# A change to a kernel

A Trainium2 kernel in raw Bass. Each change is traced through the code before it is run; then its result is given, and at the end why.

## The inputs

From the reference program:

~~~python
kernel_name = 'mk_flamingo_gated_d1_seqx_r4_356c52'
~~~

The reference program's inputs, by name, type and shape:

~~~text
x: float32 [32, 128, 512]
ctx_2048: float32 [32, 128, 512]
g_xattn: float32 [1]
g_ffn: float32 [1]
L0_xattn_q_w: float32 [512, 512]
L0_xattn_q_b: float32 [512]
L0_xattn_k_w: float32 [512, 512]
L0_xattn_k_b: float32 [512]
L0_xattn_v_w: float32 [512, 512]
L0_xattn_v_b: float32 [512]
L0_xattn_k_img_w: float32 [512, 512]
L0_xattn_k_img_b: float32 [512]
L0_xattn_v_img_w: float32 [512, 512]
L0_xattn_v_img_b: float32 [512]
L0_xattn_o_w: float32 [512, 512]
L0_xattn_o_b: float32 [512]
L0_xattn_norm_q_w: float32 [512]
L0_xattn_norm_k_w: float32 [512]
L0_xattn_norm_k_img_w: float32 [512]
L0_ffn_W_fc: float32 [2048, 512]
L0_ffn_W_proj: float32 [512, 2048]
~~~

## The kernel

This version passes the check below. Parts that the changes do not touch are left out, as marked.

~~~python
from contextlib import ExitStack
import concourse.bass as bass
from concourse import mybir
F32 = mybir.dt.float32
F16 = mybir.dt.float16
BF16 = mybir.dt.bfloat16
ALU = mybir.AluOpType
ACT = mybir.ActivationFunctionType
AX = mybir.AxisListType
P = 128
LN_EPS = 1e-5
QK_EPS = 1e-6
# ... lines 13 to 25 left out
def gated_cross_attention_kernel(nc, x, ctx_t, gains, wq_t, wk_t, wv_t, wo_t, q_b, k_b, o_b, norm_q, norm_k, v_b,
                                 w_fc_t, w_proj_t, out):
    NT = x.shape[0]
    D = x.shape[2]
    C = D // P
    HID = w_fc_t.shape[2]
    M = HID // P
    HD = 32
    H = D // HD
    J = 4
    NG = NT // J
    R = 2 * P
# ... lines 38 to 50 stand in the diff
            return stack.enter_context(nc.sbuf_tensor(name, shape, dt))
        def sem(name):
            return stack.enter_context(nc.semaphore(name))
        def sems(name, n):
            return [sem(f"{name}{i}") for i in range(n)]
        score_ps = [stack.enter_context(nc.psum_tensor(f"score_ps{i}", [P, 512], F32)) for i in range(4)]
        k_ps, q_ps, v_ps, o_ps = score_ps
        up_pair = stack.enter_context(nc.psum_tensor("up_pair", [P, 1024], F32))
        up_ps, up_b = up_pair[:, 0:512], up_pair[:, 512:1024]
        mix_ps, tr_a = (stack.enter_context(nc.psum_tensor(n, [P, 512], F32)) for n in ("mix_ps", "tr_a"))
        mt_ps = tr_a[:, 0:P]
        fc_ps = mix_ps[:, 512 - 8 * NU:512]
        pv_ps = [bank[:, 0:8 * (HD + 1)].rearrange("p (b u d) -> p b u d", b=2, d=HD + 1) for bank in (mix_ps, tr_a)]
# ... lines 64 to 69 left out
        top_pick = sb("top_pick", [P, 4, P], F16)
# ... lines 71 to 73 left out
        group_mean = sb("group_mean", [P, P], BF16)
# ... lines 75 to 95 left out
        fc_top = sb("fc_top", [P, 1])
# ... lines 97 to 121 left out
        q_raw = sb("q_raw", [P, D])
        k_raw = sb("k_raw", [P, D])
        square_out = sb("square_out", [P, D], BF16)
        q_ss = sb("q_ss", [P, 1])
        k_ss = sb("k_ss", [P, 1])
# ... lines 127 to 129 left out
        k_rms = sb("k_rms", [P, 1])
        k_weighted = sb("k_weighted", [P, D])
        q_rows = sb("q_rows", [P, 2, D], F16)
        k_rows = sb("k_rows", [P, 2, D], F16)
        qt = sb("qt", [P, 2, D], F16)
# ... lines 135 to 140 stand in the diff
        m_near = sb("m_near", [P, P], F16)
        m_sb = sb("m_sb", [P, P], F16)
        p_inv = sb("p_inv", [P, H])
        p_hi = [sb(f"p_hi{i}", [P, 512], F16) for i in range(4)]
        p_lo = [sb(f"p_lo{i}", [P, 512], F16) for i in range(4)]
# ... lines 146 to 156 left out
        ft = [sb(f"ft{i}", [P, 2 * C, R], F16) for i in range(2)]
# ... lines 158 to 160 left out
        h_ms = sb("h_ms", [P, 2])
        h_rms = sb("h_rms", [P, 2])
        h_gain = sb("h_gain", [P, 2])
        out_sb = [sb(f"out_sb{i}", [P, D]) for i in range(2)]
        big = sb("big", [P, 4 * C * 512])
# ... lines 166 to 172 stand in the diff
        consts_ready = sem("consts_ready")
        zeros_ready, ident_ready = sem("zeros_ready"), sem("ident_ready")
        small_in = sem("small_in")
        stage_in = sems("stage_in", 4)
        w_top_part, w_top_spread, w_top_ready, w_scale_ready, w_hi_ready = (
# ... lines 178 to 186 left out
        fc_top_part, fc_top_spread, fc_top_ready, ffn_consts = (
            sem(n) for n in ("fc_top_part", "fc_top_spread", "fc_top_ready", "ffn_consts"))
# ... lines 189 to 194 left out
        ctx_part_ready, ctx_spread, ctx_top_ready, ctx_step_ready, ctx_scale_ready, chi_ready, clo_ready = (
            sem(n) for n in ("ctx_part_ready", "ctx_spread", "ctx_top_ready", "ctx_step_ready", "ctx_scale_ready",
                             "chi_ready", "clo_ready"))
        q_done, k_done, v_done, o_done = (sem(n) for n in ("q_done", "k_done", "v_done", "o_done"))
        qraw_ready, kraw_ready, qss_ready, kss_ready = (
            sem(n) for n in ("qraw_ready", "kraw_ready", "qss_ready", "kss_ready"))
# ... lines 201 to 206 left out
        top_ready, mrows_ready, mt_done, mnear_ready, mt_ready, st_done = (
            sem(n) for n in ("top_ready", "mrows_ready", "mt_done", "mnear_ready", "mt_ready", "st_done"))
        attn_set = sem("attn_set")
# ... lines 210 to 218 left out
        hms_ready, hrms_ready, hgain_ready = (sem(n) for n in ("hms_ready", "hrms_ready", "hgain_ready"))
        hss_done = sem("hss_done")
        down_done, out_ready = (sem(n) for n in ("down_done", "out_ready"))
# ... lines 222 to 238 left out
        def _(sp):
# ... lines 240 to 244 left out
            def load_ternary(b):
# ... lines 246 to 274 left out
            def store(t, i):
                sp.wait_ge(out_ready, t + 1)
                sp.dma_start(out[bass.ds(t, 1), :, :], out_sb[i % 2][:, :]).then_inc(out_free[i % 2], 16)
# ... lines 278 to 286 left out
            load_ternary(0)
            load_ternary(1)
            load_tile(2, 2)
            transpose_q(0)
            transpose_k(0)
            load_ternary(2)
            transpose_x(1)
            for t in range(NT):
# ... lines 295 to 315 stand in the diff
            for i in range(LAG):
                store(NT - LAG + i, i)
            for i in range(2):
                sp.wait_ge(out_free[i], 16 * (NT // 2 + 1))
        @block.tensor
        def _(pe):
            def transpose4(dst, src, done):
                for c in range(C):
                    last = nc.tensor.transpose(dst[:, c * P:(c + 1) * P], src[:, c * P:(c + 1) * P], ident[:, :])
                last.then_inc(done, 1)
            def project(dst, hi, lo, w, done):
                for c in range(C):
# ... lines 328 to 330 left out
                    last = nc.tensor.matmul(dst[:, :], lo[:, col], w_hi[w][:, c, :], start=False, stop=(c == C - 1))
# ... lines 332 to 343 left out
            def ffn_up(g, j, f, dst, banks=2):
# ... lines 345 to 356 left out
            def ffn_down(t, blocks, dst):
                i = t // 2 % 2
                for m in blocks:
                    if t % 2 == 0 and m % 2 == 0:
                        pe.wait_ge(hlo_ready, UP * (t - t % 2) + m // 2 + 1)
                    if t == 0:
                        pe.wait_ge(tern_ready, (NU + m) // 2 + 1)
# ... lines 364 to 368 left out
            def square_sums(t):
                pe.wait_ge(hsum_ready, 2 * UP * (t // 2 + 1))
                pe.wait_ge(relu_ready, UP * (t + 2))
                for i in range(2):
                    nc.tensor.matmul(up_ps[:, i:i + 1], hh_sum[:, i * P:(i + 1) * P], ones_col[:, :], start=True,
                                     stop=True).then_inc(hss_done, 1)
# ... lines 375 to 377 left out
            def ternary_pair(p):
# ... lines 379 to 387 left out
            def ternary_half(n):
                pe.wait_ge(abs_ready, n // 2 + 1)
                pe.wait_ge(tscale_ready, n)
                group_sum(n, up_b)
            def scores(t):
                pe.wait_ge(qt_in, 16 * t + 16)
                pe.wait_ge(kt_in, 16 * t + 16)
                pe.wait_ge(qraw_ready, t + 1)
                pe.wait_ge(kraw_ready, t + 1)
# ... lines 397 to 406 left out
            def tops_t(t):
# ... lines 408 to 411 left out
                if not last_slot(t):
                    pe.wait_ge(ctx_top_ready, t + 2)
                nc.tensor.transpose(mt_ps, m_rows[:, :], ident[:, :]).then_inc(mt_done, 1)
            def scores_t(t):
                pe.wait_ge(mt_ready, t + 1)
                if t == 0:
                    pe.wait_ge(attn_set, 6)
# ... lines 419 to 429 left out
            def values(t):
# ... lines 431 to 440 left out
            def project_out(t):
                if t == 0:
                    pe.wait_ge(w_lo_ready[3], 1)
                pe.wait_ge(plo_ready, 4 * t + 4)
                pe.wait_ge(alo_ready, t + 1)
                project(o_ps, at_hi, at_lo, 3, o_done)
            def spread_weight(s, dst):
                pe.wait_ge(w_top_part, s + 1)
                if s == 0:
                    pe.wait_ge(ctx_top_ready, 1)
# ... lines 451 to 453 left out
            def constant_row():
                pe.wait_ge(vb_ready, 1)
                pe.wait_ge(stage_in[3], 16)
                for c in range(C):
                    last = nc.tensor.matmul(tr_a[:, :], vb_wide[:, c, :], stage[3][:, c * D:(c + 1) * D], start=(c == 0),
                                            stop=(c == C - 1))
                last.then_inc(wov_done, 1)
            def next_keys(t):
                pe.wait_ge(plo_ready, 4 * t + 1)
                pe.wait_ge(clo_ready, t + 2)
                project(k_ps, ct_hi, ct_lo, 1, k_done)
            def next_queries(t):
                pe.wait_ge(plo_ready, 4 * t + 2)
                pe.wait_ge(xt_in, 16 * t + 16)
                project(q_ps, xt_hi, xt_lo, 0, q_done)
            def next_values(t):
                pe.wait_ge(plo_ready, 4 * t + 3)
                project(v_ps, ct_hi, ct_lo, 2, v_done)
            def attention_rows(t):
                pe.wait_ge(attn_ready, 2 * t + 2)
                transpose4(tr_a, attn, at_done)
# ... lines 475 to 539 stand in the diff
                scores(t)
                ffn_down(t - LAG, range(4, 12), mix_ps)
                tops_t(t)
                ffn_down(t - LAG, range(12, 14), mix_ps)
                if t % 2 == 0:
# ... lines 545 to 551 stand in the diff
                    next_keys(t)
                else:
                    pe.wait_ge(plo_ready, 4 * t + 1)
                    ffn_down(NT - LAG, range(0, 4), k_ps)
                if t % 2 == 0:
                    need(pe, hms_ready, pairs_before(g, j))
                ffn_up(g, j, 1, up_ps)
                if more:
                    next_queries(t)
                else:
                    ffn_down(NT - LAG, range(4, 8), k_ps)
                pe.wait_ge(mt_ready, t + 1)
                pe.wait_ge(out_ready, t - LAG + 1)
                values(t)
                ffn_up(g, j, 2, up_b)
                attention_rows(t)
# ... lines 568 to 572 left out
                if t + 2 < NT:
                    next_context(t)
                ffn_up(g, j, 3, up_ps)
                if more:
                    ffn_down(t + 1 - LAG, range(0, 4), mix_ps)
# ... lines 578 to 586 left out
            project_first(k_ps, ct_hi, chi_ready, ct_lo, clo_ready, 1, k_done)
            constant_row()
            project_first(v_ps, ct_hi, chi_ready, ct_lo, clo_ready, 2, v_done)
            spread_weight(3, up_ps)
# ... lines 591 to 601 stand in the diff
            square_sums(NT - LAG)
            ffn_down(NT - 3, range(8, 16), tr_a)
            pe.wait_ge(out_ready, NT - 3)
            for j in range(2):
                for f in range(UP):
                    ffn_up(NG, j, f, score_ps[f], 4)
            ffn_down(NT - 2, range(0, 16), mix_ps)
            square_sums(NT - 2)
            pe.wait_ge(out_ready, NT - 2)
            ffn_down(NT - 1, range(0, 16), tr_a)
        @block.scalar
        def _(act):
# ... lines 614 to 618 left out
            def x_hi(t):
                act.wait_ge(xn_ready, t + 1)
                need(act, xt_in, 16 * (t - 1))
                copy_hi(x_rows[:, 0, :], xn[:, :], xhi_ready)
            def q_hi(t):
                act.wait_ge(qrms_ready, t + 1)
                need(act, qt_in, 16 * t)
                nc.scalar.activation(q_rows[:, 0, :], q_raw[:, :], ACT.Identity, scale=q_rms[:, :]).then_inc(qhi_ready, 1)
            def k_hi(t):
                act.wait_ge(kw_ready, t + 1)
                act.wait_ge(krms_ready, t + 1)
                need(act, kt_in, 16 * t)
                nc.scalar.activation(k_rows[:, 0, :], k_weighted[:, :], ACT.Identity,
                                     scale=k_rms[:, :]).then_inc(khi_ready, 1)
            def context_hi(t, par):
                act.wait_ge(ctx_scale_ready, t + 1)
                need(act, v_done, t)
                nc.scalar.activation(ct_hi[:, :], ctx_sb[par][:, :], ACT.Identity,
                                     scale=ctx_scale[:, :]).then_inc(chi_ready, 1)
            def square_sum(t, raw, raw_ready, total, done, other, others):
                act.wait_ge(raw_ready, t + 1)
                need(act, done, t)
                need(act, other, others)
                nc.scalar.activation(square_out[:, :], raw[:, :], ACT.Square,
                                     accum_out=total[:, :]).then_inc(done, 1)
            def v_hi_of(t):
                act.wait_ge(v_done, t + 1)
                need(act, pv_done, 4 * t)
                copy_hi(v_hi[:, :, 0:HD], v_ps[:, :].rearrange("p (h d) -> p h d", d=HD), vhi_ready, V_SCALE)
            def relu(g, j, f, src):
# ... lines 649 to 653 left out
            def halves(g, j, f):
# ... lines 655 to 660 left out
            def squares(g, j, f):
# ... lines 662 to 672 left out
            def ternary_abs(p):
# ... lines 674 to 678 left out
            def ternary_sign(p):
                nc.scalar.activation(ternary_place(p), ternary_source(p), ACT.Sign).then_inc(sign_ready, 1)
            def ternary(p):
                if p < NU:
                    ternary_abs(p)
                    ternary_sign(p)
            def raw_scale(p):
                act.wait_ge(gsum_done, 2 * p + 2)
                need(act, tsigned_ready, p - TD + 1)
                copy_hi(t_scale[p % TD][:, :], up_pair[:, :], raw_ready)
            def normed_hi(t):
                act.wait_ge(x1n_ready, t + 1)
                need(act, ft_in, 16 * t)
                copy_hi(x1_rows[:, 0, :], x1n[:, :], fhi_ready)
            def top_pairs(t):
                if t == 0:
                    act.wait_ge(attn_set, 6)
                act.wait_ge(top_ready, 4 * t + 4)
# ... lines 697 to 699 left out
            def tops(t):
                act.wait_ge(mt_done, t + 1)
                need(act, st_done, t)
                nc.scalar.activation(m_near[:, :], mt_ps, ACT.Identity, scale=top_sign[:, :]).then_inc(mnear_ready, 1)
# ... lines 704 to 719 left out
            def softmax(t):
                for b in range(4):
                    exps(t, b)
                    probs_hi(t, b)
            def attention_hi(t):
                act.wait_ge(at_done, t + 1)
# ... lines 726 to 794 stand in the diff
                normed_hi(t - 1)
                if more:
                    context_hi(t + 1, (t + 1) % 2)
                top_pairs(t)
                tops(t)
                softmax(t)
                relu(g, j, 0, up_b)
                if more:
                    square_sum(t + 1, k_raw, kraw_ready, k_ss, kss_ready, qss_ready, t + 1)
                halves(g, j, 0)
                relu(g, j, 1, up_ps)
                if more:
                    k_hi(t + 1)
                    square_sum(t + 1, q_raw, qraw_ready, q_ss, qss_ready, kss_ready, t + 2)
                squares(g, j, 0)
                halves(g, j, 1)
# ... lines 811 to 821 left out
                relu(g, j, 3, up_ps)
                halves(g, j, 3)
                squares(g, j, 3)
            for s in range(3):
# ... lines 826 to 830 left out
                if s == 1:
                    context_hi(0, 0)
            square_sum(0, q_raw, qraw_ready, q_ss, qss_ready, kss_ready, 0)
            weight_sum(3)
            q_hi(0)
            square_sum(0, k_raw, kraw_ready, k_ss, kss_ready, qss_ready, 1)
            k_hi(0)
            v_hi_of(0)
# ... lines 839 to 852 stand in the diff
                for f in range(UP):
                    relu(NG, j, f, score_ps[f])
                    halves(NG, j, f)
                    squares(NG, j, f)
        @block.vector
        def _(dve):
# ... lines 859 to 880 left out
            def context_top(t, spread=tr_a):
                dve.wait_ge(ctx_spread, t + 1)
                need(dve, ctx_step_ready, 3 * t)
                nc.vector.tensor_reduce(ctx_top[:, :], spread[:, 0:P], AX.X, ALU.max).then_inc(ctx_top_ready, 1)
            def output_scale(par, top):
                return nc.vector.tensor_scalar(o_unscale[par][:, :], top[:, :], TINY, o_unscale0[:, :], ALU.max, ALU.mult)
            def context_scale(t, par):
                dve.wait_ge(ctx_top_ready, t + 1)
# ... lines 889 to 904 left out
            def x_lo(t):
                need(dve, xt_in, 16 * (t - 1))
                sub_lo(x_rows[:, 1, :], xn[:, :], x_rows[:, 0, :], xhi_ready, t + 1, xlo_ready)
            def q_lo(t):
                dve.wait_ge(qhi_ready, t + 1)
                need(dve, qt_in, 16 * t)
                nc.vector.scalar_tensor_tensor(out=q_rows[:, 1, :], in0=q_raw[:, :], scalar=q_rms[:, :],
                                               in1=q_rows[:, 0, :], op0=ALU.mult, op1=ALU.subtract).then_inc(qlo_ready, 1)
            def k_lo(t):
                dve.wait_ge(khi_ready, t + 1)
                need(dve, kt_in, 16 * t)
                nc.vector.scalar_tensor_tensor(out=k_rows[:, 1, :], in0=k_weighted[:, :], scalar=k_rms[:, :],
                                               in1=k_rows[:, 0, :], op0=ALU.mult, op1=ALU.subtract).then_inc(klo_ready, 1)
            def context_lo(t, par):
# ... lines 919 to 923 left out
            def q_out(t):
                dve.wait_ge(q_done, t + 1)
                need(dve, qlo_ready, t)
                nc.vector.scalar_tensor_tensor(out=q_raw[:, :], in0=q_ps[:, :], scalar=q_unscale[:, :], in1=qb_sb[:, :],
                                               op0=ALU.mult, op1=ALU.add).then_inc(qraw_ready, 1)
            def k_out(t):
                dve.wait_ge(k_done, t + 1)
                need(dve, klo_ready, t)
                nc.vector.scalar_tensor_tensor(out=k_raw[:, :], in0=k_ps[:, :], scalar=k_unscale[:, :], in1=kb_sb[:, :],
                                               op0=ALU.mult, op1=ALU.add).then_inc(kraw_ready, 1)
            def v_lo_of(t):
# ... lines 935 to 939 left out
            def ffn_out(g, j, src):
                dve.wait_ge(down_done, J * g + j - LAG + 1)
                dve.wait_ge(hgain_ready, pairs_before(g, j))
                dve.wait_ge(out_free[j % 2], 16 * (2 * g - 1 + j // 2))
                nc.vector.scalar_tensor_tensor(out=out_sb[j % 2][:, :], in0=src[:, :], scalar=h_gain[:, j % 2:j % 2 + 1],
                                               in1=x1[j][:, :], op0=ALU.mult, op1=ALU.add).then_inc(out_ready, 1)
            def hidden_mean_square(g, j):
                n = pairs_before(g, j)
                dve.wait_ge(hss_done, 2 * n)
                nc.vector.tensor_scalar(h_ms[:, :], up_ps[:, 0:2], ms_scale[:, :], FFN_EPS, ALU.mult,
                                        ALU.add).then_inc(hms_ready, 1)
# ... lines 951 to 956 left out
            def ternary_clip(p):
                dve.wait_ge(raw_ready, p + 1)
                nc.vector.tensor_scalar(t_scale[p % TD][:, :], t_scale[p % TD][:, :], TERNARY_CLIP, None,
                                        ALU.max).then_inc(tscale_ready, 2)
                ternary_mask(p)
            def ternary_half(n):
# ... lines 963 to 969 left out
            def ternary_signed(p):
                dve.wait_ge(sign_ready, p + 1)
                dve.wait_ge(tscale_ready, 2 * p + 2)
                nc.vector.tensor_tensor(ternary_place(p), ternary_place(p), t_scale[p % TD][:, :], ALU.mult).then_inc(tsigned_ready, 1)
            def ternary_final(p):
                dve.wait_ge(tsigned_ready, p + 1)
                dve.wait_ge(tmask_ready, p + 1)
                nc.vector.tensor_tensor(ternary_place(p), ternary_place(p), abs_w[p % TABS][:, :], ALU.mult).then_inc(tern_ready, 1)
            def normed_lo(t):
                need(dve, ft_in, 16 * t)
                sub_lo(x1_rows[:, 1, :], x1n[:, :], x1_rows[:, 0, :], fhi_ready, t + 1, flo_ready)
            def score_top(t, b):
# ... lines 982 to 984 left out
                if t == 0 and b == 0:
                    dve.wait_ge(attn_set, 7)
                nc.vector.tensor_reduce(m_rows[:, HD * b:HD * b + 4], score_ps[b][:, :].rearrange("p (u k) -> p u k", k=P),
                                        AX.X, ALU.max).then_inc(top_ready, 1)
            def tops_t(t):
                dve.wait_ge(mnear_ready, t + 1)
                need(dve, st_done, t)
                nc.vector.scalar_tensor_tensor(out=m_sb[:, :], in0=mt_ps, scalar=top_part[:, :], in1=m_near[:, :],
                                               op0=ALU.mult, op1=ALU.subtract).then_inc(mt_ready, 1)
            def probs_lo(t, b):
                need(dve, pv_done, 4 * t + b - 3)
                sub_lo(p_lo[b][:, :], score_ps[b][:, :], p_hi[b][:, :], phi_ready, 4 * t + b + 1, plo_ready)
            def x1_out(t, j):
                dve.wait_ge(o_done, t + 1)
                dve.wait_ge(xb_ready, t + 1)
                nc.vector.scalar_tensor_tensor(out=x1[j][:, :], in0=o_ps[:, :], scalar=o_unscale[j % 2][:, :], in1=xb[:, :],
                                               op0=ALU.mult, op1=ALU.add).then_inc(x1_ready, 1)
            def x1_stats(t, j):
                dve.wait_ge(x1_ready, t + 1)
                need(dve, x1n_ready, t)
                row_stats(x1[j][:, :], ln2_raw, ln2_mv, ln2_in, ln2_ready, t)
            def attention(t, i):
# ... lines 1007 to 1023 left out
            def weight_scale(s, spread):
                dve.wait_ge(w_top_spread, s + 1)
                nc.vector.tensor_reduce(w_top_all[:, s:s + 1], spread[:, 0:P], AX.X, ALU.max).then_inc(w_top_ready, 1)
# ... lines 1027 to 1031 left out
            def weight_lo(s):
# ... lines 1033 to 1049 left out
            def next_rows(t):
                x_stats(t, t % 4, t // J + 1)
            def next_context(t):
                context_max(t, t % 2, t // 2 + 1)
            def ffn_scales():
                dve.wait_ge(fc_top_spread, 1)
                nc.vector.tensor_reduce(fc_top_all[:, :], up_ps[:, 0:P], AX.X, ALU.max).then_inc(fc_top_ready, 1)
# ... lines 1057 to 1062 left out
                chain(nc.vector.tensor_scalar(ms_scale[:, :], tmp_c[:, 0:1], 1.0 / HID, None, ALU.mult))
                nc.vector.tensor_tensor(out_gain[:, :], h_unscale[:, :], gain[:, 1:2], ALU.mult).then_inc(ffn_consts, 1)
            def attention_lo(t):
                need(dve, o_done, t)
                sub_lo(at_lo[:, :], tr_a[:, :], at_hi[:, :], ahi_ready, t + 1, alo_ready)
# ... lines 1068 to 1168 stand in the diff
                score_tops(t)
                normed_lo(t - 1)
                tops_t(t)
                if more:
                    context_lo(t + 1, (t + 1) % 2)
                if t % 2 == 0:
                    hidden_mean_square(g, j)
                probs_lo(t, 0)
                ffn_out(g, j, mix_ps)
                probs_lo(t, 1)
                probs_lo(t, 2)
                probs_lo(t, 3)
                if more:
                    k_out(t + 1)
                if t + 2 < NT:
                    next_rows(t + 2)
# ... lines 1185 to 1204 left out
            for r in range(0, P, GROUP):
                nc.vector.memset(group_mean[r:r + GROUP, r:r + GROUP], 0.5 / GROUP).then_inc(consts_ready, 1)
# ... lines 1207 to 1216 left out
            nc.vector.tensor_scalar(top_part[:, :], top_is_lo[:, :], 1.0 / TOP_SCALE, None, ALU.mult).then_inc(attn_set, 1)
            nc.vector.tensor_scalar(top_sign[:, :], top_is_lo[:, :], 2.0 / TOP_SCALE, -1.0 / TOP_SCALE, ALU.mult,
                                    ALU.add).then_inc(attn_set, 1)
            nc.vector.tensor_scalar(top_pick[:, :, :], top_rows[:, :].unsqueeze(2).to_broadcast([P, 4, P]), -TOP_SCALE, None,
                                    ALU.mult).then_inc(attn_set, 1)
            nc.vector.memset(log_p[:, :], LOG_P_SCALE).then_inc(attn_set, 1)
            nc.vector.memset(v_hi[:, :, HD:HD + 1], 1.0).then_inc(attn_set, 1)
            nc.vector.memset(v_lo[:, :, HD:HD + 1], 0.0).then_inc(attn_set, 1)
            nc.vector.memset(m_rows[:, :], 0.0).then_inc(attn_set, 1)
# ... lines 1226 to 1245 left out
            chain(nc.vector.tensor_reduce(qk_top[:, :], qk_norm[:, :], AX.X, ALU.max, apply_absolute_value=True))
# ... lines 1247 to 1250 left out
            q_lo(0)
# ... lines 1252 to 1255 left out
            weight_scale(3, up_ps)
            k_lo(0)
            constant_row()
            v_lo_of(0)
            context_top(1, up_ps[:, P:2 * P])
# ... lines 1261 to 1271 stand in the diff
            ffn_out(NG, 0, k_ps)
            ffn_out(NG, 1, tr_a)
            hidden_mean_square(NG, 2)
            ffn_out(NG, 2, mix_ps)
            ffn_out(NG, 3, tr_a)
        @block.gpsimd
        def _(pool):
# ... lines 1279 to 1305 left out
            def k_weight(t):
                if t == 0:
                    pool.wait_ge(qkn_ready, 1)
                pool.wait_ge(kraw_ready, t + 1)
                need(pool, klo_ready, t)
                nc.gpsimd.tensor_tensor(k_weighted[:, :], k_raw[:, :], qk_norm[:, :], ALU.mult).then_inc(kw_ready, 1)
# ... lines 1312 to 1323 left out
            def hidden_sum(g, j, f):
# ... lines 1325 to 1327 left out
                pool.wait_ge(hh_ready, piece(J * g + j, f) + 1)
                need(pool, hsum_ready, 2 * UP * pairs_before(g, j) + n - 1)
                nc.gpsimd.tensor_tensor(hh_sum[:, :], hh_sum[:, :], hh_sb[f % 2][:, :], ALU.add).then_inc(hsum_ready, 1)
                if n == 2 * UP - 1:
                    pool.wait_ge(hsum_ready, 2 * UP * pairs_before(g, j) + n)
                    nc.gpsimd.tensor_tensor(hh_sum[:, 0:R], hh_sum[:, 0:R], hh_sum[:, R:2 * R], ALU.add).then_inc(hsum_ready, 1)
            def hidden_gain(g, j):
                n = pairs_before(g, j)
                t = J * g + j
                pool.wait_ge(hms_ready, n)
# ... lines 1338 to 1348 left out
            def slot(t):
                g, j = t // J, t % J
                more, first, up, down = not last_slot(t), t == 0, t >= 2, t >= J
                if not first:
                    x1_norm(t - 1, (t - 1) % J)
                if t > 2:
# ... lines 1355 to 1360 stand in the diff
                if more:
                    k_weight(t + 1)
                    k_rms_of(t + 1)
                if up:
# ... lines 1365 to 1369 left out
                if t + 2 < NT:
# ... lines 1371 to 1435 left out
~~~

## The check

Each version is built for the chip and then run in the instruction-level simulator with its race detector on. The run must end, and the outputs must be finite and agree with the reference within bounds. A version can fail by a data race, a semaphore race, a deadlock, NaN or inf, wrong values, a read of memory that it has not written, or a refusal by the build. The simulator fills memory that was never written with NaN and refuses most reads of bytes that still belong to an earlier tile.

## Change 1, to the kernel above

~~~diff
--- before.py
+++ after.py
@@ -38,13 +38,11 @@
     UP = 4
     LAG = 4
     NU = HID * D // (P * 512)
-    PAIRS = (4, 4, 4, 4)
-    FIRST = (0, 4, 8, 12)
-    RAW = FIRST[2]
-    TD = 2
+    RAW = NU // 2
+    TD = 3
     TABS = 4
     TAHEAD = 3
-    assert C == 4 and M == 4 * UP and H == 16 and NT % J == 0 and sum(PAIRS) == NU
+    assert C == 4 and M == 4 * UP and H == 16 and NT % J == 0
     stack = ExitStack()
     with stack:
         def sb(name, shape, dt=F32):
@@ -135,6 +133,7 @@
         kt = sb("kt", [P, 2, D], F16)
         qt_hi, qt_lo = qt[:, 0, :], qt[:, 1, :]
         kt_hi, kt_lo = kt[:, 0, :], kt[:, 1, :]
+        warm_rows = top_pick[:, :, :].rearrange("p u k -> p (u k)")[:, 0:384]
         v_hi = sb("v_hi", [P, H, HD + 1], F16)
         v_lo = sb("v_lo", [P, H, HD + 1], F16)
         m_rows = sb("m_rows", [P, P])
@@ -166,7 +165,7 @@
         stage = [big[:, s * 2048:(s + 1) * 2048] for s in range(4)]
         ht_hi, ht_lo = ([big[:, o + 4096 * i:o + 4096 * i + 2048].bitcast(F16) for i in range(2)] for o in (0, 2048))
         abs_w = [sb(f"abs_w{i}", [P, 1024], BF16) for i in range(TABS)]
-        t_scale = [sb(f"t_scale{i}", [P, 1024], BF16) for i in range(TD)]
+        t_scale = [sb(f"t_scale{i}", [P, 1024], BF16) for i in range(2)] + [out_sb[1][:, :].bitcast(BF16)]
         vb_wide = x1[0][:, :].rearrange("p (c k) -> p c k", c=C)
         ob_in = x1[1]
         nk_in = x1[2]
@@ -295,21 +294,22 @@
                 if t > 0:
                     transpose_x1(t - 1)
                 if t == 2:
-                    load_ternary(6)
+                    load_ternary(5)
+                if t == 3:
+                    load_ternary(7)
                 if t + 3 < NT:
                     load_tile(t + 3, (t + 3) % 4)
                 if t == 0:
                     load_ternary(3)
                 if t == 1:
                     load_ternary(4)
-                    load_ternary(5)
-                if t == 2:
-                    load_ternary(7)
                 if t >= LAG:
                     store(t - LAG, t % LAG)
                 if t + 1 < NT:
                     transpose_k(t + 1)
                     transpose_q(t + 1)
+                if t == 2:
+                    load_ternary(6)
                 if t + 2 < NT:
                     transpose_x(t + 2)
             transpose_x1(NT - 1)
@@ -475,65 +475,104 @@
             def next_context(t):
                 pe.wait_ge(ctx_part_ready, t + 3)
                 spread(tr_a, ctx_part[:, :], ctx_spread, ident_b)
+            def warm(n):
+                for _ in range(n):
+                    nc.tensor.matmul(mix_ps[:, 0:384], group_mean[:, :], warm_rows, start=True, stop=True)
             def early_slot(t):
-                p = FIRST[t]
+                p = 4 * t
                 scores(t)
                 if t == 0:
-                    pe.wait_ge(ctx_top_ready, 2)
-                ternary_pair(p)
+                    pe.wait_ge(attn_set, 6)
+                    ternary_pair(1)
+                else:
+                    ternary_pair(4)
+                warm(14)
                 tops_t(t)
+                warm(4)
                 scores_t(t)
-                ternary_pair(p + 1)
+                if t == 1:
+                    ternary_pair(5)
+                warm(6)
                 next_keys(t)
                 next_queries(t)
-                ternary_pair(p + 2)
                 pe.wait_ge(mt_ready, t + 1)
                 values(t)
                 attention_rows(t)
+                ternary_pair(p + 2)
                 next_values(t)
                 project_out(t)
                 ternary_pair(p + 3)
                 next_context(t)
             def middle_slot(t):
-                g, j, n = 0, t, 2 * FIRST[t]
+                g, j = 0, t
+                n = NU + 6 * (t - 2)
                 scores(t)
                 if t == 2:
                     pe.wait_ge(fc_top_part, 1)
                     pe.wait_ge(raw_ready, RAW)
                     spread(up_ps, fc_top[:, :], fc_top_spread)
                 ternary_half(n)
+                warm(14)
                 tops_t(t)
                 ternary_half(n + 1)
+                warm(4)
                 scores_t(t)
-                ternary_half(n + 2)
                 if t == 2:
+                    warm(8)
                     next_keys(t)
+                    ternary_half(n + 2)
+                    next_queries(t)
                     pe.wait_ge(tern_ready, NU // 2)
                     pe.wait_ge(fc_top_ready, 1)
-                ffn_up(g, j, 0, up_ps, 1)
-                if t == 3:
+                    ffn_up(g, j, 0, up_ps, 1)
+                else:
+                    ffn_up(g, j, 0, up_ps, 1)
                     next_keys(t)
-                ternary_half(n + 3)
-                if t == 2:
-                    next_queries(t)
-                    ffn_up(g, j, 1, up_ps, 1)
-                else:
+                    ternary_half(n + 2)
                     ffn_up(g, j, 1, up_ps, 1)
                     next_queries(t)
                 pe.wait_ge(mt_ready, t + 1)
                 values(t)
+                ternary_half(n + 3)
+                ffn_up(g, j, t - 1, up_ps, 1)
+                attention_rows(t)
                 ternary_half(n + 4)
-                ffn_up(g, j, 2, up_ps, 1)
-                attention_rows(t)
+                next_values(t)
+                if t == 2:
+                    ffn_up(g, j, 2, up_ps, 1)
+                project_out(t)
                 ternary_half(n + 5)
-                next_values(t)
-                ternary_half(n + 6)
-                project_out(t)
-                ternary_half(n + 7)
                 next_context(t)
                 ffn_up(g, j, 3, up_ps, 1)
                 if t + 1 == J:
                     ffn_down(0, range(0, 4), mix_ps)
+            def join_slot(t):
+                g, j = 1, 0
+                scores(t)
+                ternary_half(2 * NU - 4)
+                ffn_down(0, range(4, 12), mix_ps)
+                tops_t(t)
+                ternary_half(2 * NU - 3)
+                square_sums(0)
+                scores_t(t)
+                pe.wait_ge(hms_ready, 1)
+                ffn_up(g, j, 0, up_ps, 1)
+                next_keys(t)
+                ternary_half(2 * NU - 2)
+                ffn_up(g, j, 1, up_ps, 1)
+                next_queries(t)
+                ternary_half(2 * NU - 1)
+                ffn_up(g, j, 2, up_ps, 1)
+                next_values(t)
+                ffn_down(0, range(12, 16), mix_ps)
+                pe.wait_ge(mt_ready, t + 1)
+                pe.wait_ge(out_ready, 1)
+                values(t)
+                attention_rows(t)
+                project_out(t)
+                next_context(t)
+                ffn_up(g, j, 3, up_ps, 1)
+                ffn_down(1, range(0, 4), mix_ps)
             def slot(t):
                 g, j = t // J, t % J
                 more = not last_slot(t)
@@ -545,7 +584,7 @@
                     square_sums(t - LAG)
                 scores_t(t)
                 ffn_down(t - LAG, range(14, 16), mix_ps)
-                if t == J:
+                if t == J + 1:
                     pe.wait_ge(tscale_ready, 2 * NU)
                 ffn_up(g, j, 0, up_b)
                 if more:
@@ -591,11 +630,14 @@
             pe.wait_ge(w_top_ready, 4)
             pe.wait_ge(ctx_part_ready, 2)
             spread(up_ps[:, P:2 * P], ctx_part[:, :], ctx_spread, ident_b)
+            pe.wait_ge(ctx_top_ready, 2)
+            ternary_pair(0)
             for t in range(2):
                 early_slot(t)
             for t in range(2, J):
                 middle_slot(t)
-            for t in range(J, NT):
+            join_slot(J)
+            for t in range(J + 1, NT):
                 slot(t)
             ffn_down(NT - LAG, range(12, 16), k_ps)
             ffn_down(NT - 3, range(0, 8), tr_a)
@@ -726,69 +768,108 @@
                 need(act, o_done, t)
                 copy_hi(at_hi[:, :], tr_a[:, :], ahi_ready)
             def early_slot(t):
-                p = FIRST[t]
-                if t > 0:
-                    ternary(p + TAHEAD - 1)
+                p = 4 * t
                 context_hi(t + 1, (t + 1) % 2)
-                if t > 0:
-                    normed_hi(t - 1)
-                raw_scale(p)
+                if t == 1:
+                    normed_hi(0)
+                    raw_scale(4)
                 top_pairs(t)
                 tops(t)
+                ternary(2 if t == 0 else 5)
                 softmax(t)
                 raw_scale(p + 1)
                 square_sum(t + 1, k_raw, kraw_ready, k_ss, kss_ready, qss_ready, t + 1)
-                ternary_abs(p + TAHEAD)
+                ternary_abs(3 if t == 0 else 6)
                 square_sum(t + 1, q_raw, qraw_ready, q_ss, qss_ready, kss_ready, t + 2)
                 k_hi(t + 1)
                 attention_hi(t)
                 q_hi(t + 1)
-                ternary_sign(p + TAHEAD)
+                ternary_sign(3 if t == 0 else 6)
+                raw_scale(p + 2)
                 v_hi_of(t + 1)
-                raw_scale(p + 2)
                 x_hi(t + 2)
-                ternary(p + TAHEAD + 1)
+                ternary(4 if t == 0 else 7)
                 raw_scale(p + 3)
-                ternary(p + TAHEAD + 2)
+                if t == 1:
+                    ternary(8)
             def middle_slot(t):
-                g, j, p = 0, t, FIRST[t]
+                g, j = 0, t
+                normed_hi(t - 1)
                 if t == 2:
-                    ternary(p + TAHEAD - 1)
+                    ternary(9)
+                context_hi(t + 1, (t + 1) % 2)
+                top_pairs(t)
+                tops(t)
+                if t == 3:
+                    ternary(13)
+                softmax(t)
+                if t == 2:
+                    square_sum(t + 1, k_raw, kraw_ready, k_ss, kss_ready, qss_ready, t + 1)
+                    ternary_abs(10)
+                    k_hi(t + 1)
+                    square_sum(t + 1, q_raw, qraw_ready, q_ss, qss_ready, kss_ready, t + 2)
+                    act.wait_ge(ffn_consts, 1)
+                    relu(g, j, 0, up_ps)
+                    halves(g, j, 0)
+                else:
+                    relu(g, j, 0, up_ps)
+                    square_sum(t + 1, k_raw, kraw_ready, k_ss, kss_ready, qss_ready, t + 1)
+                    halves(g, j, 0)
+                    relu(g, j, 1, up_ps)
+                    k_hi(t + 1)
+                    square_sum(t + 1, q_raw, qraw_ready, q_ss, qss_ready, kss_ready, t + 2)
+                    squares(g, j, 0)
+                    halves(g, j, 1)
+                q_hi(t + 1)
+                if t == 2:
+                    ternary_sign(10)
+                    squares(g, j, 0)
+                    relu(g, j, 1, up_ps)
+                attention_hi(t)
+                if t == 2:
+                    halves(g, j, 1)
+                    squares(g, j, 1)
+                    ternary(11)
+                else:
+                    ternary(14)
+                    relu(g, j, 2, up_ps)
+                    squares(g, j, 1)
+                v_hi_of(t + 1)
+                if t == 2:
+                    relu(g, j, 2, up_ps)
+                halves(g, j, 2)
+                x_hi(t + 2)
+                squares(g, j, 2)
+                ternary(12 if t == 2 else 15)
+                relu(g, j, 3, up_ps)
+                halves(g, j, 3)
+                squares(g, j, 3)
+            def join_slot(t):
+                g, j = 1, 0
                 normed_hi(t - 1)
                 context_hi(t + 1, (t + 1) % 2)
                 top_pairs(t)
                 tops(t)
                 softmax(t)
-                if t == 2:
-                    act.wait_ge(ffn_consts, 1)
-                    square_sum(t + 1, k_raw, kraw_ready, k_ss, kss_ready, qss_ready, t + 1)
-                    relu(g, j, 0, up_ps)
-                else:
-                    relu(g, j, 0, up_ps)
-                    square_sum(t + 1, k_raw, kraw_ready, k_ss, kss_ready, qss_ready, t + 1)
-                    relu(g, j, 1, up_ps)
+                relu(g, j, 0, up_ps)
+                square_sum(t + 1, k_raw, kraw_ready, k_ss, kss_ready, qss_ready, t + 1)
                 halves(g, j, 0)
+                relu(g, j, 1, up_ps)
                 k_hi(t + 1)
                 square_sum(t + 1, q_raw, qraw_ready, q_ss, qss_ready, kss_ready, t + 2)
-                if t == 2:
-                    relu(g, j, 1, up_ps)
                 squares(g, j, 0)
                 halves(g, j, 1)
                 q_hi(t + 1)
-                ternary(p + TAHEAD)
+                relu(g, j, 2, up_ps)
+                v_hi_of(t + 1)
+                squares(g, j, 1)
+                halves(g, j, 2)
                 attention_hi(t)
-                relu(g, j, 2, up_ps)
-                squares(g, j, 1)
-                ternary(p + TAHEAD + 1)
-                v_hi_of(t + 1)
-                halves(g, j, 2)
                 x_hi(t + 2)
-                ternary(p + TAHEAD + 2)
                 squares(g, j, 2)
                 relu(g, j, 3, up_ps)
                 halves(g, j, 3)
                 squares(g, j, 3)
-                ternary(p + TAHEAD + 3)
             def slot(t):
                 g, j = t // J, t % J
                 more = not last_slot(t)
@@ -839,14 +920,14 @@
             ternary(0)
             x_hi(1)
             weight_hi(3)
+            raw_scale(0)
             ternary(1)
-            ternary_abs(2)
-            ternary_sign(2)
             for t in range(2):
                 early_slot(t)
             for t in range(2, J):
                 middle_slot(t)
-            for t in range(J, NT):
+            join_slot(J)
+            for t in range(J + 1, NT):
                 slot(t)
             normed_hi(NT - 1)
             for j in range(2):
@@ -1068,101 +1149,151 @@
             def score_tops(t):
                 for b in range(4):
                     score_top(t, b)
-            def early_slot(t):
-                p = FIRST[t]
+            def ternary_products(p):
+                ternary_signed(p)
+                ternary_final(p)
+            def first_slot():
+                score_tops(0)
+                ternary_clip(0)
+                tops_t(0)
+                context_lo(1, 1)
+                weight_lo(3)
+                probs_lo(0, 0)
+                ternary_signed(0)
+                probs_lo(0, 1)
+                ternary_final(0)
+                probs_lo(0, 2)
+                next_context(2)
+                probs_lo(0, 3)
+                k_out(1)
+                next_rows(2)
+                q_out(1)
+                attention(0, 0)
+                attention(0, 1)
+                k_lo(1)
+                ternary_clip(1)
+                attention_lo(0)
+                q_lo(1)
+                ternary_products(1)
+                v_lo_of(1)
+                ternary_clip(2)
+                x_lo(2)
+                x1_out(0, 0)
+                x1_stats(0, 0)
+                context_top(2)
+                context_scale(2, 0)
+                ternary_clip(3)
+            def second_slot():
+                score_tops(1)
+                ternary_products(2)
+                tops_t(1)
+                context_lo(2, 0)
+                normed_lo(0)
+                ternary_signed(3)
+                probs_lo(1, 0)
+                ternary_final(3)
+                probs_lo(1, 1)
+                ternary_clip(4)
+                probs_lo(1, 2)
+                next_context(3)
+                probs_lo(1, 3)
+                k_out(2)
+                next_rows(3)
+                q_out(2)
+                attention(1, 0)
+                attention(1, 1)
+                k_lo(2)
+                ternary_products(4)
+                attention_lo(1)
+                q_lo(2)
+                ternary_clip(5)
+                v_lo_of(2)
+                ternary_products(5)
+                x_lo(3)
+                x1_out(1, 1)
+                x1_stats(1, 1)
+                context_top(3)
+                context_scale(3, 1)
+                ternary_clip(6)
+                nc.vector.tensor_reduce(fc_top[:, :], fc_ps, AX.X, ALU.max).then_inc(fc_top_part, 1)
+                ternary_products(6)
+                normed_lo(1)
+                ternary_clip(7)
+            def middle_slot(t):
+                n = NU + 6 * (t - 2)
+                p = n // 2
                 score_tops(t)
-                if t > 0:
-                    ternary_signed(p - 1)
-                    ternary_final(p - 1)
+                if t == 2:
+                    ffn_scales()
+                else:
+                    normed_lo(t - 1)
+                ternary_half(n)
                 tops_t(t)
                 context_lo(t + 1, (t + 1) % 2)
-                if t == 0:
-                    weight_lo(3)
-                    probs_lo(t, 0)
-                    ternary_clip(p)
-                    probs_lo(t, 1)
-                    ternary_signed(p)
-                    probs_lo(t, 2)
-                    ternary_final(p)
-                    probs_lo(t, 3)
-                else:
-                    ternary_clip(p)
-                    normed_lo(t - 1)
-                    probs_lo(t, 0)
-                    ternary_signed(p)
-                    probs_lo(t, 1)
-                    ternary_final(p)
-                    probs_lo(t, 2)
-                    probs_lo(t, 3)
+                if t == 2:
+                    ternary_products(7)
+                ternary_half(n + 1)
+                probs_lo(t, 0)
+                ternary_signed(p)
+                probs_lo(t, 1)
+                ternary_final(p)
+                probs_lo(t, 2)
+                next_context(t + 2)
+                probs_lo(t, 3)
                 k_out(t + 1)
+                ternary_half(n + 2)
                 next_rows(t + 2)
                 q_out(t + 1)
                 attention(t, 0)
                 attention(t, 1)
                 k_lo(t + 1)
-                next_context(t + 2)
+                ternary_half(n + 3)
                 attention_lo(t)
-                ternary_clip(p + 1)
                 q_lo(t + 1)
+                ternary_products(p + 1)
                 v_lo_of(t + 1)
-                ternary_signed(p + 1)
-                ternary_final(p + 1)
+                ternary_half(n + 4)
                 x_lo(t + 2)
                 x1_out(t, t)
                 x1_stats(t, t)
                 context_top(t + 2)
                 context_scale(t + 2, t % 2)
-                ternary_clip(p + 2)
-                ternary_signed(p + 2)
-                ternary_final(p + 2)
-                ternary_clip(p + 3)
-                if t == 1:
-                    ternary_signed(p + 3)
-                    ternary_final(p + 3)
-                    nc.vector.tensor_reduce(fc_top[:, :], fc_ps, AX.X, ALU.max).then_inc(fc_top_part, 1)
-            def middle_slot(t):
-                p, n = FIRST[t], 2 * FIRST[t]
+                ternary_half(n + 5)
+                ternary_products(p + 2)
+            def join_slot(t):
+                n = 2 * NU - 4
                 score_tops(t)
                 normed_lo(t - 1)
                 ternary_half(n)
                 tops_t(t)
-                if t == 2:
-                    ffn_scales()
                 context_lo(t + 1, (t + 1) % 2)
+                hidden_mean_square(1, 0)
                 ternary_half(n + 1)
-                ternary_half(n + 2)
                 probs_lo(t, 0)
-                ternary_signed(p)
+                ternary_signed(NU - 2)
                 probs_lo(t, 1)
-                ternary_final(p)
+                ternary_final(NU - 2)
                 probs_lo(t, 2)
+                next_context(t + 2)
                 probs_lo(t, 3)
                 k_out(t + 1)
-                ternary_half(n + 3)
+                ternary_half(n + 2)
                 next_rows(t + 2)
                 q_out(t + 1)
                 k_lo(t + 1)
+                ternary_half(n + 3)
+                ternary_products(NU - 1)
+                q_lo(t + 1)
+                v_lo_of(t + 1)
+                ffn_out(1, 0, mix_ps)
                 attention(t, 0)
                 attention(t, 1)
-                ternary_half(n + 4)
-                next_context(t + 2)
                 attention_lo(t)
-                ternary_half(n + 5)
-                q_lo(t + 1)
-                ternary_signed(p + 1)
-                v_lo_of(t + 1)
-                ternary_half(n + 6)
-                ternary_final(p + 1)
                 x_lo(t + 2)
-                x1_out(t, t)
-                x1_stats(t, t)
+                x1_out(t, 0)
+                x1_stats(t, 0)
                 context_top(t + 2)
                 context_scale(t + 2, t % 2)
-                ternary_signed(p + 2)
-                ternary_final(p + 2)
-                ternary_half(n + 7)
-                ternary_signed(p + 3)
-                ternary_final(p + 3)
             def slot(t):
                 g, j = t // J, t % J
                 more = not last_slot(t)
@@ -1261,11 +1392,12 @@
             output_constants()
             context_scale(1, 1)
             x_lo(1)
-            for t in range(2):
-                early_slot(t)
+            first_slot()
+            second_slot()
             for t in range(2, J):
                 middle_slot(t)
-            for t in range(J, NT):
+            join_slot(J)
+            for t in range(J + 1, NT):
                 slot(t)
             normed_lo(NT - 1)
             hidden_mean_square(NG, 0)
@@ -1355,6 +1487,8 @@
                     hidden_lo((t - 1) // J, (t - 1) % J, 3)
                     hidden_sum((t - 1) // J, (t - 1) % J, 3)
                 if not first:
+                    if t < J:
+                        pool.wait_ge(top_ready, 4 * t + 1)
                     rows_plus_constant(t, j)
                 if down and t % 2 == 0:
                     hidden_gain(g, j)
~~~

### Trace

1. The hunks in order.
- Constants: `PAIRS` and `FIRST` go, `RAW = NU // 2`, `TD` goes from 2 to 3.
- `warm_rows`: a [128, 384] view of `top_pick`.
- `t_scale` gains a third slot over `out_sb[1]`.
- Sync queue: ternary loads 5, 6 and 7 move later.
- PE: `warm` writes `mix_ps[:, 0:384]`; `early_slot` and `middle_slot` are reordered; `join_slot(4)` is new; the `tscale_ready` wait moves to t = J + 1; `ternary_pair(0)` moves ahead of the loop.
- ACT: the same slots are rewritten, and `raw_scale(0)` is hoisted.
- DVE: `first_slot`, `second_slot` and `join_slot` are new and `middle_slot` is rewritten; the `fc_top` reduce moves.
- Pool: for t = 1..3 there is a wait on `top_ready`.

2. Constants and shapes. C = 4 gives D = 512 and M = 16 gives HID = 2048, so NU = 2048*512/(128*512) = 16. `RAW` is 8, as before. `out_sb[1]` is 512 fp32, which is 1024 bf16, the size of the other `t_scale` slots. Slot 2 serves p = 2, 5, 8, 11, 14. Its last reader is `ternary_signed(NU - 2)` on DVE in the join slot. The first output into `out_sb[1]` is `ffn_out(1, 1)` in slot 5, later on DVE. The small growth comes only from views. Early users of `out_sb[1]` before `raw_scale(2)`, if any, are left out.

3. Are the `warm` operands written? PE waits `attn_set >= 6` in slot 0. The `top_pick` write is the third of the seven `attn_set` increments printed, so it is covered. `group_mean` is an operand of the group sums, whose wait is left out. Both operands are 2-byte types in SBUF, and the output is 384 fp32 in one bank.

4. Does `warm` damage `fc_ps` (columns 384:512 of the same bank) or meet a reader? `start=True` clears the bits of the bank but not its data, as the Trainium skill's PSUM page says, so finished sums survive. Readers of `mix_ps` before the join slot are DVE `attention`, which ends before `attention_rows` (`attn_ready, 2 * t + 2`), and the `fc_top` reduce. In slot 2 PE waits `fc_top_part >= 1` before its first `warm`. Both readers are past before a later `warm` writes.

5. Is the `fc_top` reduce too early, now that it stands before `ternary_clip(7)`? `context_top(3)` precedes it and waits `ctx_spread >= 4`. PE increments that in `next_context(1)`, issued after `ternary_pair(7)`. The tensor engine page says matmuls complete in program order, so pair 7 has landed.

6. Raw pairs with TD = 3.
- Slot 0: `raw_scale(0)` needs gsum 2. PE gives it before the loop, after `ctx_top_ready >= 2` has freed `up_ps[:, P:2P]`.
- `raw_scale(3)` needs `tsigned_ready >= 1`, given by `ternary_signed(0)`.
- Slot 1: `raw_scale(4)` needs 2, from `ternary_products(1)`. `raw_scale(6)` needs 4, from `ternary_signed(3)`. `raw_scale(7)` needs 5, from `ternary_products(4)`.
- `ternary_clip(7)` brings `tscale_ready` to 16, which `ternary_half(16)` awaits.

These close.

7. Half sums. t = 2 covers n = 16..21, t = 3 covers 22..27, and the join slot covers 28..31. The products are p = 8, 9, 10, then 11, 12, 13, then 14, 15. ACT supplies 9, 10, 11, 12 in slot 2 and 13, 14, 15 in slot 3, each ahead of the PE wait `abs_ready >= n // 2 + 1`. In slot 3 PE's `ternary_half(25)` follows `values`, and DVE takes it after `attention` and `k_lo`, which is consistent.

8. ACT slot 2 places `q_hi(3)` before `squares(0, 2, 0)`. Could Pool need the squares before it makes `q_rms`? Those Pool lines are left out, so this stays open. The Pool wait `top_ready >= 4t + 1` needs only `scores(t)` and `score_top(t, 0)`, and neither needs `rows_plus_constant(t)`.

9. Join slot, first part (t = 4). PE runs half(28), `ffn_down` 4:12 (tern up to 14, met by products 13), half(29), then `square_sums(0)`. DVE runs half(28), then `hidden_mean_square(1, 0)`, then half(29). PE does not wait on DVE's half(29) before `square_sums`, so `hms_ready` reaches 1. `next_keys`, half(30), `ffn_up` 1, `next_queries`, half(31) and `ffn_up` 2 find their DVE and ACT partners in order. `ternary_products(15)` gives `tern_ready` 16 for `ffn_down(0, range(12, 16))`.

10. Join slot, second part. PE runs:
`next_values(t)`, `ffn_down(0, range(12, 16), mix_ps)`, `pe.wait_ge(mt_ready, t + 1)`, `pe.wait_ge(out_ready, 1)`, `values(t)`.
`out_ready` first rises in `ffn_out(1, 0, mix_ps)`. On DVE that call stands directly after `v_lo_of(t + 1)`, that is, `v_lo_of(5)`. What does `v_lo_of(5)` need? Its body is left out. It forms the low part against `v_hi`, which `v_hi_of(5)` produces and signals with `vhi_ready`.

11. What does `v_hi_of(5)` need? The body is printed: `act.wait_ge(v_done, t + 1)` gives 6, met by `next_values(4)`. Then `need(act, pv_done, 4 * t)` gives `pv_done >= 20`. How many increments has `pv_done` before `values(4)`? `probs_lo` waits `4 * t + b - 3` to reuse `p_lo[b]` after the previous slot's block b, so each `values` call adds four. Slots 0 to 3 give 16. The value 20 comes only from `values(4)`, which must finish before `v_hi` is overwritten.

12. The cycle is: PE `values(4)` waits for `out_ready` 1; DVE `ffn_out(1, 0)` is queued behind `v_lo_of(5)`; that waits for ACT `v_hi_of(5)`; that waits for `pv_done` 20 from `values(4)`. Could another order of arrival break it? The queues issue in order, and no other instruction raises `out_ready` from 0 or `pv_done` past 16. Even without the `vhi_ready` wait, `v_lo_of(5)` overwrites the `v_lo` that `values(4)` has yet to read, so it must wait on the same PE work. The suspicion does not close.

13. Is this new? In `slot`, DVE runs `ffn_out(g, j, mix_ps)` between `probs_lo(t, 0)` and `probs_lo(t, 1)`, far ahead of any `v_lo_of`. In the early and middle slots `values` has no `out_ready` wait. Only the join slot combines the wait with the late `ffn_out`.

14. Ranking. The cycle of step 12 stands on every schedule; its single unprinted link is the wait inside `v_lo_of`. The `q_hi` order of step 8 is only possible, and would also be a hang. No race, bad read or build refusal was found ahead of them. The forecast is that the kernel stops in slot 4, with PE at `out_ready`, ACT at `pv_done` and DVE in `v_lo_of(5)`.

Verdict before the run: it deadlocks (chance of passing: 4 in 100).

### Result

The version deadlocked.

~~~text
DeadlockException: Deadlock detected!
simulate(): machine quiescent with 6 timeline(s) still parked — deadlock:
  Core 0: ACT waits for PE, PE waits for DVE, DVE waits for ACT.
  Core 0: ACT is stuck at I-12475 (Activation, kernel.py:657): pv_done (Sem192) is 16 and must be >= 20. PE I-2344 (Matmult, kernel.py:439) would add 1, but comes 12 instructions after I-2332, where PE is stuck; 111 more instructions would add to it.
  Core 0: PE is stuck at I-2332 (EventSemaphore, just before kernel.py:437): out_ready (Sem218) is 0 and must be >= 1. DVE I-16069 (TensorScalarPtr, kernel.py:1025) would add 1, but comes 3 instructions after I-16064, where DVE is stuck; 31 more instructions would add to it.
  Core 0: DVE is stuck at I-16064 (EventSemaphore, just before kernel.py:1018): vhi_ready (Sem177) is 5 and must be >= 6. ACT I-12475 (Activation, kernel.py:657) would add 1, but ACT is stuck at it; 26 more instructions would add to it.
  Core 0: SP is stuck at I-158 (DMACopy, kernel.py:276): out_ready (Sem218) is 0 and must be >= 1. DVE I-16069 (TensorScalarPtr, kernel.py:1025) would add 1, but comes 3 instructions after I-16064, where DVE is stuck; 31 more instructions would add to it.
  Core 0: PL is stuck at I-19040 (EventSemaphore, just before kernel.py:1462): hh_ready (Sem211) is 9 and must be >= 10. ACT I-12478 (Activation, kernel.py:712) would add 1, but comes 2 instructions after I-12475, where ACT is stuck; 118 more instructions would add to it.
~~~

## Trying a fix

Steps 10 to 12 found it. PE waits at `out_ready` (0, must be 1) before `values(4)`; DVE waits in `v_lo_of(5)` at `vhi_ready` (5, must be 6), ahead of `ffn_out(1, 0, mix_ps)`; ACT's `v_hi_of(5)` needs `pv_done` 20 but has 16. `ffn_out` must precede `v_lo_of(5)`.

~~~diff
--- before.py
+++ after.py
@@ -1285,6 +1285,6 @@
                 ternary_products(NU - 1)
                 q_lo(t + 1)
+                ffn_out(1, 0, mix_ps)
                 v_lo_of(t + 1)
-                ffn_out(1, 0, mix_ps)
                 attention(t, 0)
                 attention(t, 1)
~~~

PE has issued the last `ffn_down(0, range(12, 16), mix_ps)` before it waits, so `ffn_out` can read the bank and raise `out_ready`. Then `values(4)` frees `v_hi` for ACT and `v_lo` for DVE. The wait on `out_ready` still protects `mix_ps`. The `hgain_ready` and `out_free` waits are likely met. The remaining risk is a hidden fault: the left-out Pool order in slot 4, or the shared `out_sb[1]` in slot 5. Chance of passing: 82 in 100.

The patched version passed the check.

The pass confirms that swapping two lines breaks the ring and that slots 4 and later then run to the end with matching values; the patched version was not run on a chip. It cures the fault: every wait stays, and `values` still follows the bank's reader. Nothing of the change is given up except the order of these two calls. The run shows the `hgain_ready` and `out_free` waits, called likely, to be met. No other printed slot has this order.

## Why change 1 failed

The deciding rule comes from the code and is confirmed by the message: a wait must not sit ahead, on its own queue, of the instruction that its producer needs. Before the change, tile 4 ran through `slot`, where `ffn_out` stands between two `probs_lo` calls. The semaphore counts are the program's own, and the Trainium skill's hang page names unsatisfiable semaphore waits as a cause of hangs, so a chip would hang too (not run).

The trace in hindsight. The forecast was right, and by the real cause. Steps 10 to 12 decided it. One clause is false: step 14 calls the wait inside `v_lo_of` the single unprinted link, but the body of `values`, which raises `pv_done`, is left out too, and step 11 inferred its count. The forecast does not change.

The wait inside `v_lo_of` was inferred in steps 10 and 12, and the message shows it. The four increments per `values` call were also inferred, from `4 * t + b - 3`, and the count that the message gives after four slots confirms them.

Step 8's doubt about `q_hi(3)` before `squares(0, 2, 0)` is settled as no hang: all three engines reached slot 4. Step 2's open point, early users of `out_sb[1]`, is covered only as far as the pass of the patched version, which keeps that slot.

To carry over. When a new slot function reorders several in-order queues and puts a cross-engine wait before a block, take the instruction that satisfies the wait and check every instruction ahead of it on its queue for a need that leads back to the block, including buffer-reuse waits such as `pv_done`.
